# A change to a kernel

A Trainium2 kernel in raw Bass. Each change is traced through the code before it is run; then its result is given, and at the end why.

## The inputs

From the reference program:

~~~python
kernel_name = 'mk_rec_standalone_d1_rec_r8_705aee'
_drawn_inputs = setup_inputs
def setup_inputs(seed: int=0):
    np.random.seed(seed)
    _w = jnp.asarray
    def _rec_inputs():
        import jax
        import jax.numpy as jnp
        _rk = jax.random.key(seed)
        r_input = jax.random.randint(jax.random.fold_in(_rk, 1), (512, 200), 23, 149997, jnp.int32)
        return r_input
    r_input = _rec_inputs()
    def _L0_rec_setup():
        import jax, jax.numpy as jnp
        import numpy as np
        NTOKEN = 18750
        NINP = 64
        NHID = 2 * NINP
        NEDGE = 300000
        B, L = (64, 200)
        def gcn_conv(x, W, b, src, dst, n):
            h = x @ W
            deg = jnp.zeros((n,), h.dtype).at[dst].add(1.0) + 1.0
            dinv = jax.lax.rsqrt(deg)
            norm = dinv[src] * dinv[dst]
            agg = jax.ops.segment_sum(h[src] * norm[:, None], dst, num_segments=n)
            return agg + h * (dinv * dinv)[:, None] + b
        key = jax.random.key(seed)
        ks = jax.random.split(key, 8)
        def xavier(k, shape):
            scale = (2.0 / (shape[0] + shape[1])) ** 0.5
            return scale * jax.random.normal(k, shape, jnp.float32)
        emb = xavier(ks[0], (NTOKEN, NINP)).at[0].set(0.0)
        W1 = xavier(ks[1], (NINP, NHID))
        b1 = jnp.zeros((NHID,), jnp.float32)
        W2 = xavier(ks[2], (NHID, NINP))
        b2 = jnp.zeros((NINP,), jnp.float32)
        edge_index = jax.random.randint(ks[3], (2, NEDGE), 0, NTOKEN, dtype=jnp.int32).astype(jnp.int64)
        inp = jax.random.randint(ks[4], (B, L), 0, NTOKEN, dtype=jnp.int32).astype(jnp.int64)
        input_timestamp = jax.random.randint(ks[5], (B, L), 0, 37500, dtype=jnp.int32).astype(jnp.int64)
        return {'emb': emb, 'W1': W1, 'b1': b1, 'W2': W2, 'b2': b2, 'input': inp, 'input_timestamp': input_timestamp, 'edge_index': edge_index}
    _L0_rec_all = _L0_rec_setup()
    _L0_rec_in = {k: v for k, v in _L0_rec_all.items() if k in ('emb', 'W1', 'b1', 'W2', 'b2', 'input_timestamp', 'edge_index')}
    del _L0_rec_all
    return {'r_input': r_input, 'L0_rec_emb': _L0_rec_in['emb'], 'L0_rec_W1': _L0_rec_in['W1'], 'L0_rec_b1': _L0_rec_in['b1'], 'L0_rec_W2': _L0_rec_in['W2'], 'L0_rec_b2': _L0_rec_in['b2'], 'L0_rec_input_timestamp': _L0_rec_in['input_timestamp'], 'L0_rec_edge_index': _L0_rec_in['edge_index']}
def setup_inputs(seed=0):
    import zlib
    import numpy as np
    out = dict(_drawn_inputs(seed))
    spreads = {'L0_rec_b1': (0.0, 0.1), 'L0_rec_b2': (0.0, 0.1)}
    factors = {'L0_rec_emb': 8.0, 'L0_rec_W1': 8.0}
    for name, (base, spread) in spreads.items():
        noise = np.random.default_rng([zlib.crc32(name.encode()), seed]).standard_normal(out[name].shape)
        drawn = base * np.exp(spread * noise) if base else spread * noise
        out[name] = jnp.asarray(drawn.astype(out[name].dtype))
    for name, factor in factors.items():
        out[name] = (out[name] * factor).astype(out[name].dtype)
    return out
~~~

## The kernel

This version passes the check below. Parts that the changes do not touch are left out, as marked.

~~~python
# ... lines 1 to 3 stand in the diff
ALU = mybir.AluOpType
ACT = mybir.ActivationFunctionType
AX = mybir.AxisListType
F32 = mybir.dt.float32
BF16 = mybir.dt.bfloat16
I32 = mybir.dt.int32
I16 = mybir.dt.int16
P = 128
NODES, F, HID, EDGES = 18750, 64, 128, 300000
BATCH, SEQ = 512, 200
REQS = BATCH * SEQ
RT = REQS // P
LAST = NODES - 1
OG = 10
# ... lines 18 to 24 stand in the diff
PADB = BB * NBATCH
FULLB = NODES // P
TAIL = NODES - FULLB * P
PARTS = 3
ROW = PARTS * F
ARENA = 260 * ROW
CHUNKS, SB = 5, 16
COLS = (1 << SB) // P
# ... lines 33 to 41 left out
HH = 8
TT = 4
HALVES = EC // HH
HU = 6
SUP, SPE, WIN = 3, 38, 3
CELLS = BLOCKS // WIN
ST = SPE * CELLS
ZB0 = SPE * SUP
ZB = BLOCKS - ZB0
ZT, ZLAST = 18, 10
DT = (ZB - 1) * ZT + ZLAST
OV, THIRD = 48, 17
OT = 3 * SPE
ZOFF = (SPE + 1) * 512 - ZB0 * P
HIGH = SPE + 1
BT = 4
NB = -(-ST // BT)
NPAIR = -(-NB // 2)
GT = -(-ST // P)
DZ, DO = GT * P, GT * P + ZT * ZB
RING = 18
OHRING = 6
UR = 4
FREE_FROM = 24
# ... lines 66 to 78 stand in the diff
            return ctx.enter_context(nc.sbuf_tensor(name, shape, dt))
        def sem(name):
            return ctx.enter_context(nc.semaphore(name))
# ... lines 82 to 84 left out
        acc = arena[:, PADB * ROW:PADB * ROW + 2 * PADB * F].bitcast(F32)
        acc3 = acc.rearrange("p (b f) -> p b f", f=F)
# ... lines 87 to 113 left out
        src_of, beyond, o_list = k_e[:, 0:P].bitcast(I32), k_e[:, P:2 * P], k_e[:, 2 * P:3 * P]
# ... lines 115 to 117 left out
        io_r = sb("io_r", [P, RT], I32)
# ... lines 119 to 127 left out
        zring = sb("zring", [P, RING, ROW], BF16)
        zoh = sb("zoh", [P, RING, P], BF16)
        ooh = sb("ooh", [P, OHRING, SUP * P], BF16)
        res = sb("res", [P, 2, BB * F], F32)
# ... lines 132 to 146 left out
        ahead = sb("ahead", [P, 2, GT + 1], F32)
        row_f = sb("row_f", [P, GT + 1], F32)
# ... lines 149 to 155 stand in the diff
        lead_h = sb("lead_h", [P, 2, ROWS], BF16)
        tmp = sb("tmp", [P, SUP, F], F32)
# ... lines 158 to 166 left out
        rowf = sb("rowf", [P, 1], F32)
# ... lines 168 to 178 left out
        b1r = sb("b1r", [HID, P], F32)
        b2r = sb("b2r", [P, F], F32)
# ... lines 181 to 201 stand in the diff
        xoh = diff[:, 0:P // 2].bitcast(BF16)
        xends = sb("xends", [1, 2], F32)
        xends_i = sb("xends_i", [1, 2], I32)
# ... lines 205 to 207 left out
        py = [psum[2:4], psum[4:6]]
# ... lines 209 to 220 left out
        step = sem("step")
# ... lines 222 to 264 left out
        evac = sem("evac")
# ... lines 266 to 268 left out
        gathered = [sem(f"gathered{u}") for u in range(RING)]
        zmm = sem("zmm")
        z_evac = sem("z_evac")
# ... lines 272 to 282 left out
        held = sem("held")
# ... lines 284 to 295 left out
        tab1_out = [sem(f"tab1_out{n}") for n in range(UR)]
        tab_in = [sem(f"tab_in{n}") for n in range(4)]
# ... lines 298 to 310 stand in the diff
        put = [sem(f"put{q}") for q in range(QG)]
        block = ctx.enter_context(nc.Block())
        OH_STEP = 2 * HU - HU // 3
        HFREE = 8
        FREE = 2
        PIECES = [(0, 37), (37, 74), (74, 110), (110, BLOCKS)]
# ... lines 317 to 321 left out
        def cut_last():
            what, stride, src, dst, before, wide, cut = steps[-1]
# ... lines 324 to 376 left out
        def open_batch(sl):
            return CELLS * sl // BT
        def close_batch(sl):
# ... lines 380 to 385 stand in the diff
                if layer or sl not in LATE:
# ... lines 387 to 389 left out
            if layer == 0:
                for sl in LATE:
# ... lines 392 to 399 stand in the diff
                while left and given + len(now) < goal and (left[0][2] or j >= wait_until):
                    now = now + [left.pop(0)]
                    kind, blk, n = now[-1]
# ... lines 403 to 408 left out
        PLAN, MINI = zip(*(planned(layer) for layer in range(2)))
        ITEMS = [[item for now in plan for item in now] for plan in PLAN]
        FIRST_ITEM = [[sum(len(now) for now in plan[:j]) for j in range(NB + 1)] for plan in PLAN]
        NI = len(ITEMS[0])
# ... lines 413 to 415 left out
        def units_of(layer):
# ... lines 417 to 419 left out
            return sorted(((b, n, min(at, NB)) for b, n, at in units), key=lambda unit: unit[2])
        UNITS = [units_of(layer) for layer in range(2)]
# ... lines 422 to 429 stand in the diff
            return layer * len(range(u, NI, RING))
# ... lines 431 to 439 left out
        PREPARED = prep_at(GT - 1) + 6
        LIST_AT = PREPARED + 3
# ... lines 442 to 453 left out
        def _(sp):
# ... lines 455 to 488 left out
            def unit_out(layer, u, b, n):
                if layer == 0:
                    sp.wait_ge(unit_lo, u + 1)
                    sp.dma_start(table1[b * P:(b + n) * P, :].rearrange("(b p) f -> p b f", p=P),
# ... lines 493 to 504 stand in the diff
                    sp.wait_ge(rel_out, 16 * (p * 2 * BT // P + 1))
                sp.dma_start(srow[:, p % 2, :],
                             srel[p * 2 * BT:(p + 1) * 2 * BT, :].rearrange("t e -> (t e)").rearrange("(a x) -> a x", a=1)
                             .to_broadcast([P, 2 * BT * P])).then_inc(srow_in[p % 2], 16)
            rel_store(0)
            for layer in range(2):
                lag = LAG if layer == 0 else 4
                for p in range(NPAIR):
                    for j in (2 * p - 7, 2 * p - 6):
# ... lines 514 to 519 left out
                        for unit in units_at(layer, j - lag):
# ... lines 521 to 526 stand in the diff
                if layer == 0:
                    for p in range(2):
                        sources_in(1, p)
                    for n in range(UR):
                        sp.wait_ge(tab1_out[n], 16 * TAB1[n])
                    sp.wait_ge(ymm, NB + FREE)
                    sp.wait_ge(redone, 1)
# ... lines 534 to 546 stand in the diff
            pool.iota(it_y[:, 0:1], pattern=[[1, 1]], base=0, channel_multiplier=1).then_inc(iotas, 1)
            pool.iota(iorep[:, :, :], pattern=[[1, BLOCKS], [0, TT]], base=0, channel_multiplier=0,
# ... lines 549 to 554 left out
            for k in range(7, SB):
                dst, bits, q = sgn_l[:, k - 7, :], SB - 7, k - 7
# ... lines 557 to 571 left out
            def cell_rows(g):
# ... lines 573 to 576 left out
                pool.indirect_dma_start(
                    out=cell_row[:, g % 2, :], out_offset=None, in_=flat,
                    in_offset=bass.IndirectOffsetOnAxis(ap=begin[:, g:g + 1], axis=0)).then_inc(cell_in[g % 2], 16)
# ... lines 580 to 583 left out
            pool.wait_ge(begin_ready, 2)
# ... lines 585 to 590 stand in the diff
                rows_of = (table, table1)[layer]
# ... lines 592 to 594 left out
                else:
                    for n in range(UR):
                        pool.wait_ge(tab1_out[n], 16 * TAB1[n])
                between = {}
                if layer == 0:
                    for g in range(1, GT):
# ... lines 601 to 606 stand in the diff
                        what(*((g, g + 1) if what is rank_rows else (g,)))
                    if kind != "z" and not listed:
                        pool.wait_ge(o_sources, 1)
                        listed = True
                    col = n * ZB + blk if kind == "z" else ZT * ZB + n * SPE + blk
                    pool.wait_ge(zmm, layer * NI + i + 1)
# ... lines 613 to 618 stand in the diff
                with pool.If(many >= 1):
                    pool.wait_ge(x_begin, layer + 1)
                    pool.dma_start(k_a.rearrange("p (q e) -> p q e", e=P), line.rearrange("(q p) e -> p q e", p=P)).then_inc(x_keys, 16)
                    with pool.Fori(0, ALL) as t:
                        pool.wait_ge(x_idx, t + (layer * ALL + 1))
                        pool.sem_inc(held, 1)
                        pool.indirect_dma_start(
                            out=zring[:, 0, :], out_offset=None, in_=rows_of,
                            in_offset=bass.IndirectOffsetOnAxis(ap=xsrc[:, 0:1], axis=0)).then_inc(x_got[layer], 16)
                    pool.wait_ge(x_sums, layer + 1)
                    if layer == 0:
                        for n in range(UR):
                            pool.wait_ge(tab1_out[n], 16 * TAB1[n])
                        for lo, up in PIECES:
                            pool.dma_start(table1[lo * P:up * P, :].rearrange("(b p) f -> p b f", p=P),
# ... lines 634 to 675 stand in the diff
        def _(act):
# ... lines 677 to 738 left out
            for layer in range(2):
                for j in range(NB + LAG):
                    if j < NB:
                        act.wait_ge(ymm, layer * NB + j - 1 + FREE)
                        for h in range(2):
                            act.wait_ge(gmm, 2 * layer * NB + 2 * j + h + 1)
                            act.activation(grow[:, j % 2, h * 2 * ROW:(h + 1) * 2 * ROW], pg[h][:, 0:2 * ROW],
                                           ACT.Copy).then_inc(evac, 1)
                    if layer == 0 and 1 <= j < RANKED:
                        rank(EARLY + (j - 1) // 2, (j - 1) % 2)
                    if layer == 0:
                        for u, b, n in units_at(0, j - 3):
                            act.wait_ge(unit_x, u + 1)
                            if u >= UR:
                                act.wait_ge(tab1_out[u % UR], 16 * (u // UR))
                            act.activation(xpart[:, u % UR, 0:n, 0, :], acc3[:, b:b + n, :], ACT.Copy).then_inc(unit_hi, 1)
                        for u, b, n in units_at(0, j - 5):
                            act.wait_ge(unit_res, u + 1)
                            act.activation(xpart[:, u % UR, 0:n, 1, :], b3(xres[:, u % UR, 0:n * F]), ACT.Copy).then_inc(unit_mid, 1)
# ... lines 758 to 764 stand in the diff
        def _(pe):
            visits = Count(pe, "pe_visits")
            pe.sem_inc(hist_mm, HFREE)
            pe.sem_inc(ymm, FREE)
            pe.sem_inc(zmm, RING)
# ... lines 770 to 775 left out
            def count_half(bank, h, n, steps=None):
                blk = halves[h][:, P * HH:(P + BLOCKS) * HH].rearrange("p (s j t) -> p s j t", s=HH // TT, t=TT)
# ... lines 778 to 868 left out
            for layer in range(2):
# ... lines 870 to 878 left out
                def gather(j, t, k):
                    w = (j * BT + t) % CELLS
                    e = (j % 2 * BT + t) * P
                    table_to(w * WIN + k)
                    mm = pe.matmul(pg[t // 2][:, t % 2 * ROW:(t % 2 + 1) * ROW], s_oh[:, j // 2 % 2, k, e:e + P],
                                   xtab[:, (w * WIN + k) * ROW:(w * WIN + k + 1) * ROW], start=(k == 0), stop=(k == WIN - 1))
                    if t % 2 and k == WIN - 1:
                        mm.then_inc(gmm, 1)
# ... lines 887 to 893 left out
                def rows_in(item):
                    i = place[item]
                    pe.wait_ge(gathered[i % RING], 16 * (i // RING + 1 + ring_used(layer, i % RING)))
                    return i % RING
                def z_tiles(j):
                    mini = []
                    for item in PLAN[layer][j]:
                        kind, blk, n = item
# ... lines 902 to 908 stand in the diff
                            u = rows_in(item)
                            pe.matmul(pz[:, 0:ROW], zoh[:, u, :], zring[:, u, :], start=False,
                                      stop=(n == (ZT if blk < ZB - 1 else ZLAST) - 1)).then_inc(zmm, 1)
# ... lines 912 to 934 left out
                def scatter(j, t, k):
                    c = j * BT + t
                    if c >= ST:
                        return
                    sl, w = c // CELLS, c % CELLS
                    if w == 0 and k == 0:
                        own_rows(sl)
                    mm = pe.matmul(sums(sl, k), dwin[:, j % 2, t, k * P:(k + 1) * P], grow[:, j % 2, t * ROW:(t + 1) * ROW],
                                   start=False, stop=(w == CELLS - 1 and k >= 1))
                    if k == SUP - 1 and (t == BT - 1 or c == ST - 1):
                        mm.then_inc(ymm, 1)
# ... lines 946 to 949 left out
                for j in range(NB):
                    pe.wait_ge(d_ready, layer * NB + j + 1)
                    if layer == 0:
# ... lines 953 to 955 left out
                        if j == LIST_AT + LIST_STEP * 17 + 2:
                            pe.wait_ge(o_ready, 1)
                            pe.wait_ge(lanes_ready, GT)
                            pe.transpose(pt[:, 0:OT], o_list[0:OT, :], ident[0:OT, 0:OT]).then_inc(o_tr, 1)
                        if j == LIST_AT + LIST_STEP * 17 + 6:
                            pe.wait_ge(bad_ready, 1)
# ... lines 962 to 974 stand in the diff
                with pe.If(many >= 1):
# ... lines 976 to 980 left out
                    with pe.Fori(0, ALL) as t:
# ... lines 982 to 984 left out
                        pe.sem_inc(held, 1)
# ... lines 986 to 998 left out
        def _(dve):
# ... lines 1000 to 1003 left out
            def note(ins):
                at[0] += 1
                ins.then_inc(step, 1)
            def link(ins):
                at[0] += 1
                ins.then_inc(step, 1)
                dve.wait_ge(step, at[0])
# ... lines 1011 to 1120 left out
            def requests(n):
                t0, t1 = (ccol[:, q, 0:RT] for q in range(2))
                if n == 0:
                    dve.wait_ge(req_in, 16)
                    link(dve.tensor_copy(t0.bitcast(F32), req[:, :]))
                    link(dve.tensor_scalar(t1.bitcast(F32), t0.bitcast(F32), 0.0, float(NODES), ALU.is_lt, ALU.mult))
# ... lines 1127 to 1139 stand in the diff
                    if n == RND0 + 3:
                        dve.wait_ge(count_tr, 1)
# ... lines 1142 to 1251 left out
            for h in range(2):
# ... lines 1253 to 1256 left out
                link(dve.tensor_scalar(z_at[:, at_z], got_z, 15, None, ALU.logical_shift_right))
            link(dve.tensor_scalar(sidx[:, 0:ZT * ZB], sidx[:, 0:ZT * ZB], float(NODES), None, ALU.min))
# ... lines 1259 to 1264 stand in the diff
                link(dve.tensor_scalar(inside[:, GT:GT + 1], rowf[:, :], float(ZB - 1), None, ALU.is_equal))
                link(dve.tensor_scalar(bad[0:ZB, GT + 1:GT + 2], z_rows[0:ZB, ZLAST * P - 1:ZLAST * P], end[0:ZB],
                                       inside[0:ZB, GT:GT + 1], ALU.is_lt, ALU.mult))
            def prepare(j):
                for name, g in prep_steps(j):
# ... lines 1270 to 1275 stand in the diff
                    link(dve.memset(o_rows, 0.0))
                    dve.sem_inc(o_clear, 1)
# ... lines 1278 to 1308 left out
            for layer in range(2):
# ... lines 1310 to 1324 left out
                def late_out(sl):
# ... lines 1326 to 1331 left out
                    dve.tensor_tensor(rows, rows, tmp[:, :, :], ALU.add).then_inc(mini_out, 1)
# ... lines 1333 to 1341 left out
                            late_out(MINI[layer][j])
                def units_step(j):
# ... lines 1344 to 1350 stand in the diff
                            dve.wait_ge(y_evac, layer * SPE + sl + 1)
                        add = c12 if layer == 0 else b2r
# ... lines 1353 to 1358 left out
                    for u, b, n in units_at(layer, j - 2):
                        dve.wait_ge(unit_sum, u + 1)
                        dve.tensor_tensor(acc3[:, b:b + n, :], acc3[:, b:b + n, :],
                                          dinv[:, b:b + n].unsqueeze(2).to_broadcast([P, n, F]), ALU.mult).then_inc(unit_x, 1)
# ... lines 1363 to 1391 left out
                for j in range(NB):
# ... lines 1393 to 1406 left out
                    if layer and j == NB - 1:
                        dve.wait_ge(d_ready, 2 * NB)
# ... lines 1409 to 1420 stand in the diff
                    units_step(j)
                if layer == 0:
# ... lines 1423 to 1426 left out
                    link(dve.tensor_scalar(nreq[:, 1:2], nrf[:, 7:8], 1.0, None, ALU.max))
                    link(dve.tensor_scalar(nmore[:, 0:MORE], io_r[0:1, 0:MORE], 8.0, float(DONE8), ALU.mult, ALU.add))
# ... lines 1429 to 1434 stand in the diff
                        chain.add()
                        dve.max(top8[:, :], reqkey[:, :]).then_inc(x_chain, 1)
                        dve.wait_ge(x_chain, chain.value())
                        chain.add()
                        dve.match_replace(reqkey[:, :], top8[:, :], reqkey[:, :], 0.0).then_inc(x_chain, 1)
                        dve.wait_ge(x_chain, chain.value())
                        chain.add()
                        dve.tensor_copy(comp[:, bass.ds(r * 8 + DONE8, 8)], top8[:, :]).then_inc(x_chain, 1)
                        dve.wait_ge(x_chain, chain.value())
                    many = dve.value_load(flag[0:1, 0:1], min_val=0, max_val=1)
                with dve.If(many >= 1):
# ... lines 1446 to 1454 left out
                    if layer == 0:
                        for n in range(UR):
                            dve.wait_ge(tab1_out[n], 16 * TAB1[n])
# ... lines 1458 to 1464 stand in the diff
                    for c in range(CHUNKS):
                        dve.wait_ge(x_turn, layer * CHUNKS + c + 1)
                        dve.sem_inc(held, 1)
                        key = k_a[:, c * COLS:(c + 1) * COLS].bitcast(I32)
                        to = k_b[:, c * COLS:(c + 1) * COLS]
                        t0, t1, t2, t3 = (half[:, q * COLS:(q + 1) * COLS].bitcast(I32) for q in range(4))
# ... lines 1471 to 1487 left out
                    with dve.Fori(0, ALL) as t:
# ... lines 1489 to 1502 left out
                        with dve.Fori(0, s + 1) as j:
# ... lines 1504 to 1506 left out
                            dve.tensor_scalar(xoh, colf[:, :], xblk[:, bass.ds(at_blk, 1)], xdsf[:, 0:1],
                                              ALU.add, ALU.is_equal).then_inc(x_oh, 1)
# ... lines 1509 to 1515 left out
                    if layer == 0:
                        then(dve.tensor_tensor(acc3, acc3, by_root, ALU.mult))
                        for a in range(PARTS):
                            then(dve.tensor_copy(xtab4[:, :, a, :], acc3))
                            if a < PARTS - 1:
# ... lines 1521 to 1529 stand in the diff
    import concourse.bacc as bacc
    from concourse.bass_utils import run_bass_kernel_spmd
    nc = bacc.Bacc("TRN2", target_bir_lowering=False, num_devices=1)
    arrays, args = {}, []
    for name in _INS:
        a = np.ascontiguousarray(inputs[name])
        arrays["in_" + name] = a
        args.append(nc.dram_tensor("in_" + name, a.shape, mybir.dt.from_np(a.dtype), kind="ExternalInput").ap())
# ... lines 1538 to 1541 left out
~~~

## The check

Each version is built for the chip and then run in the instruction-level simulator with its race detector on. The run must end, and the outputs must be finite and agree with the reference within bounds. A version can fail by a data race, a semaphore race, a deadlock, NaN or inf, wrong values, a read of memory that it has not written, or a refusal by the build. The simulator fills memory that was never written with NaN and refuses most reads of bytes that still belong to an earlier tile.

## Change 1, to the kernel above

~~~diff
--- before.py
+++ after.py
@@ -1,3 +1,4 @@
+import math
 from contextlib import ExitStack
 import concourse.bass as bass
 from concourse import mybir
@@ -18,7 +19,7 @@
 QG = 14
 ROUND = OG * QG
 RCOLS = -(-RT // ROUND) * ROUND
-FILL = 25
+FILL = 16
 BLOCKS = -(-NODES // P)
 BB = 8
 NBATCH = 19
@@ -66,13 +67,36 @@
 RND0, RND1 = 3, 23
 DONE8 = (RND1 - RND0) * 8
 MORE = (RT - DONE8) // 8
+SLOT = 4 * P
+NROWS = SPE * SLOT
+EG, SG = 6, 2
+EARLY_COLS = EG * OG
+PER_PART, TOO_LATE = 100, 1e-4
+def slot_of(z):
+    return z + z * 37 // 256
+EMPTY = [s for s in range(SPE) if s not in [slot_of(z) for z in range(ZB)]]
+LAST_AT = slot_of(ZB - 1) * SLOT + SUP * P + LAST % P
+def key_of(row):
+    bits = ((1 << 15) - 1 - row) << 10
+    return math.ldexp(1 + bits / (1 << 23), 1) if bits < 1 << 23 else math.ldexp(1 + (bits % (1 << 23)) / (1 << 23), 1 + (bits >> 23))
+def groups_with(column):
+    for groups in range(1, SPE):
+        mean = PER_PART * (groups * SLOT - sum(s < groups for s in EMPTY) * P) / NODES
+        term = total = math.exp(-mean)
+        for n in range(1, column + 1):
+            term *= mean / n
+            total += term
+        if total < TOO_LATE:
+            return groups
+    return SPE
+GROUPS = [groups_with((q + 1) * OG - 1) for q in range(EG)]
 def gcn_program(nc, r_input, emb, w1, b1, w2, b2, edges, out):
     table = nc.dram_tensor("table", (PADB * P, ROW), BF16, kind="Internal").ap()
     srel = nc.dram_tensor("srel", (GT * P, P), I16, kind="Internal").ap()
     line = nc.dram_tensor("line", (ALL, P), F32, kind="Internal").ap()
     over = nc.dram_tensor("over", (GT * P, OV), F32, kind="Internal").ap()
     table1 = nc.dram_tensor("table1", (BLOCKS * P, ROW), BF16, kind="Internal").ap()
-    nodes = nc.dram_tensor("nodes", (NODES, F), F32, kind="Internal").ap()
+    nodes = nc.dram_tensor("nodes", (NROWS, F), F32, kind="Internal").ap()
     ctx = ExitStack()
     with ctx:
         def sb(name, shape, dt):
@@ -149,7 +173,7 @@
         row_i = sb("row_i", [P, GT + 1], I32)
         inside = sb("inside", [P, GT + 1], F32)
         begin = sb("begin", [P, GT + 1], I32)
-        bad = sb("bad", [P, GT + 3], F32)
+        bad = sb("bad", [P, GT + 4], F32)
         bad_h = sb("bad_h", [P, 1], BF16)
         flag = sb("flag", [1, 1], I32)
         lead = sb("lead", [P, 2, ROWS], I32)
@@ -181,21 +205,21 @@
         w12 = sb("w12", [P, P], F32)
         c12 = sb("c12", [P, F], F32)
         req = sb("req", [P, RT], I32)
+        eidx = sb("eidx", [P, 2, EARLY_COLS], I32)
         oidx = sb("oidx", [P, 2, ROUND], I32)
         reqkey = sb("reqkey", [P, RT], F32)
         top8 = sb("top8", [P, 8], F32)
         comp = sb("comp", [P, RCOLS], F32)
         ccol = dl[:, 0:2 * RCOLS].bitcast(I32).rearrange("p (q t) -> p q t", q=2)
         cnt = sb("cnt", [P, 1], F32)
-        nreq = sb("nreq", [1, 2], I32)
+        nreq = sb("nreq", [1, 3], I32)
         nrf = sb("nrf", [1, 8], F32)
         nmore = sb("nmore", [1, MORE + 2], F32)
         nmore_i = sb("nmore_i", [1, 1], I32)
         pbase = sb("pbase", [P, 1], F32)
         odd = sb("odd", [P, 1], F32)
         odd_i = sb("odd_i", [P, 1], I32)
-        lrow = sb("lrow", [P, F], F32)
-        fill = zring[:, :, :].rearrange("p u f -> p (u f)")[:, 0:2 * FILL * F].bitcast(F32)
+        fill = res[:, :, :].rearrange("p n f -> p (n f)")[:, 0:FILL * F]
         xblk = stepsum[:, :]
         xsrc = sb("xsrc", [P, 1], I32)
         xdsf = sb("xdsf", [P, 1], F32)
@@ -298,13 +322,11 @@
         x_sums = sem("x_sums")
         x_out = sem("x_out")
         redone = sem("redone")
-        nodes_out = sem("nodes_out")
         counts = sem("counts")
         picked = sem("picked")
         counts_in = sem("counts_in")
         count_tr = sem("count_tr")
         last_in = sem("last_in")
-        fill_ready = sem("fill_ready")
         filled = sem("filled")
         out_idx = sem("out_idx")
         round_done = sem("round_done")
@@ -380,6 +402,8 @@
             return (CELLS * (sl + 1) - 1) // BT
         LISTED, LIST_STEP, LATE_STEP = 150, 4, 25
         LATE = [sl for sl in range(SPE) if close_batch(sl) - 3 < LISTED]
+        Z_ORDER = [list(range(ZB)), [ZB - 1] + list(range(ZB - 1))]
+        Z_PLACE = [[places.index(blk) for blk in range(ZB)] for places in Z_ORDER]
         def planned(layer):
             due = {}
             for sl in range(SPE):
@@ -392,8 +416,8 @@
                     at = LISTED + 4 + LATE_STEP * LATE.index(sl)
                     late[at] = sl
                     due[at] = due.get(at, []) + [("m", sl, third) for third in range(3)]
-            left = [("z", blk, n) for blk in range(ZB) for n in range(ZT if blk < ZB - 1 else ZLAST)]
-            total, given, items, wait_until = len(left) + OT, 0, [], 10 * layer
+            left = [("z", blk, n) for blk in Z_ORDER[layer] for n in range(ZT if blk < ZB - 1 else ZLAST)]
+            total, given, items, wait_until = len(left) + OT, 0, [], 12 * layer
             for j in range(NB):
                 now = due.get(j, [])
                 goal = total * (j + 1) // NB if j < NB - 4 else total
@@ -422,8 +446,23 @@
         NU = len(UNITS[0])
         LAG = 9
         assert all(b[2] - a[2] > LAG + 1 or b[2] == NB for a, b in zip(UNITS[0], UNITS[0][UR:]))
-        NODES_OUT = sum((b < FULLB) + (b + n > FULLB) for b, n, _ in UNITS[1])
+        def stores(b, n):
+            if b < ZB0:
+                return [(b, n, b // SUP * SLOT)]
+            return [(b + i, 1, slot_of(b + i - ZB0) * SLOT + SUP * P) for i in range(n)]
+        NODE_ROWS = [part for b, n, _ in UNITS[1] for part in stores(b, n)]
+        X_ROWS = 64 + 16 * len(NODE_ROWS)
         TAB1 = [(NU - n + UR - 1) // UR for n in range(UR)]
+        LAST_UNIT = [u for u, (b, n, at) in enumerate(UNITS[1]) if b == FULLB][0]
+        def rows_out(upto, n):
+            return 16 * (TAB1[n] + sum(len(stores(b, blocks)) for b, blocks, _ in UNITS[1][n:upto:UR]))
+        def units_for(q):
+            own = [u for u, (b, n, at) in enumerate(UNITS[1]) if min(rows for _, _, rows in stores(b, n)) < GROUPS[q] * SLOT]
+            return max(own) + 1
+        UPTO = [units_for(q) for q in range(EG)]
+        STORED_AT = [UNITS[1][upto - 1][2] + 10 for upto in UPTO]
+        FILL_FROM, FILL_STEP, FILLS = 16, 2, RT // FILL
+        SCATTER_AT = 2 * (FILL_FROM + FILL_STEP * FILLS) + 16
         def units_at(layer, j):
             return [(u, b, n) for u, (b, n, at) in enumerate(UNITS[layer]) if at == j]
         def ring_used(layer, u):
@@ -493,12 +532,21 @@
                                  xpart[:, u % UR, 0:n, :, :].rearrange("p b a f -> p b (a f)")).then_inc(tab1_out[u % UR], 16)
                 else:
                     sp.wait_ge(unit_x, NU + u + 1)
-                    whole = min(n, FULLB - b)
-                    if whole:
-                        sp.dma_start(nodes[b * P:(b + whole) * P, :].rearrange("(b p) f -> p b f", p=P),
-                                     acc3[:, b:b + whole, :]).then_inc(nodes_out, 16)
-                    if whole < n:
-                        sp.dma_start(nodes[FULLB * P:NODES, :], acc3[0:TAIL, FULLB, :]).then_inc(nodes_out, 16)
+                    sp.wait_ge(tab1_out[u % UR], rows_out(u, u % UR))
+                    for b1, n1, row in stores(b, n):
+                        sp.dma_start(nodes[row:row + n1 * P, :].rearrange("(b p) f -> p b f", p=P),
+                                     acc3[:, b1:b1 + n1, :]).then_inc(tab1_out[u % UR], 16)
+            rows = out.rearrange("a b f -> (a b) f").rearrange("(p r t) f -> p r (t f)", p=P, t=FILL)
+            def fill_part(i):
+                if i == 0:
+                    for s in EMPTY:
+                        sp.dma_start(nodes[s * SLOT + SUP * P:(s + 1) * SLOT, :], acc3[:, BLOCKS, :]).then_inc(last_in, 16)
+                    sp.wait_ge(tab1_out[LAST_UNIT % UR], rows_out(LAST_UNIT + 1, LAST_UNIT % UR))
+                    sp.dma_start(fill.rearrange("p (t f) -> p t f", f=F),
+                                 nodes[LAST_AT:LAST_AT + 1, :].unsqueeze(1).to_broadcast([P, FILL, F])).then_inc(last_in, 16)
+                else:
+                    sp.wait_ge(last_in, 16 * (len(EMPTY) + 1))
+                    sp.dma_start(rows[:, i - 1, :], fill).then_inc(filled, 16)
             def sources_in(layer, p):
                 sp.wait_ge(s_ready, layer * NPAIR + max(p - 1, 0) + FREE)
                 if layer == 0:
@@ -521,6 +569,8 @@
                             unit_out(layer, *unit)
                     if layer == 0 or p >= 2:
                         sources_in(layer, p)
+                    if layer and p >= FILL_FROM and (p - FILL_FROM) % FILL_STEP == 0 and (p - FILL_FROM) // FILL_STEP <= FILLS:
+                        fill_part((p - FILL_FROM) // FILL_STEP)
                 for j in range(2 * NPAIR - 7, NB + lag + 1):
                     for unit in units_at(layer, j - lag):
                         unit_out(layer, *unit)
@@ -534,13 +584,7 @@
                     for n, (lo, up) in enumerate(PIECES):
                         sp.dma_start(xtab[:, lo * ROW:up * ROW].rearrange("p (b f) -> p b f", f=ROW),
                                      table1[lo * P:up * P, :].rearrange("(b p) f -> p b f", p=P)).then_inc(tab_in[n], 16)
-            sp.wait_ge(nodes_out, 16 * NODES_OUT)
-            sp.wait_ge(redone, 2)
-            sp.dma_start(lrow[:, :], nodes[LAST:LAST + 1, :].to_broadcast([P, F])).then_inc(last_in, 16)
-            rows = out.rearrange("a b f -> (a b) f").rearrange("(p r t) f -> p r (t f)", p=P, t=FILL)
-            sp.wait_ge(fill_ready, 1)
-            sp.dma_start(rows, fill.unsqueeze(1).to_broadcast([P, RT // FILL, FILL * F])).then_inc(filled, 16)
-            sp.wait_ge(filled, 16)
+            sp.wait_ge(filled, 16 * FILLS)
         @block.gpsimd
         def _(pool):
             pool.iota(io_r[:, :], pattern=[[1, RT]], base=0, channel_multiplier=0).then_inc(iotas, 1)
@@ -585,6 +629,26 @@
             pool.indirect_dma_start(
                 out=z_rows[0:ZB, :], out_offset=None, in_=flat,
                 in_offset=bass.IndirectOffsetOnAxis(ap=begin[0:ZB, GT:GT + 1], axis=0)).then_inc(z_in, 16)
+            result = out.rearrange("a b f -> (a b) f")
+            def early_gather(t):
+                if t == 0:
+                    pool.wait_ge(picked, 1)
+                    pool.wait_ge(last_in, 16 * (len(EMPTY) + 1))
+                if t % OG == 0:
+                    for n in range(UR):
+                        pool.wait_ge(tab1_out[n], rows_out(UPTO[t // OG], n))
+                pool.indirect_dma_start(
+                    out=acc[:, t * F:(t + 1) * F], out_offset=None, in_=nodes[0:GROUPS[t // OG] * SLOT, :],
+                    in_offset=bass.IndirectOffsetOnAxis(ap=eidx[:, 0, t:t + 1], axis=0)).then_inc(put[t // OG], 16)
+            def early_scatter(t):
+                if t == 0:
+                    pool.wait_ge(filled, 16 * FILLS)
+                if t % OG == 0:
+                    pool.wait_ge(put[t // OG], 16 * OG)
+                pool.indirect_dma_start(
+                    out=result, out_offset=bass.IndirectOffsetOnAxis(ap=eidx[:, 1, t:t + 1], axis=0),
+                    in_=acc[:, t * F:(t + 1) * F], in_offset=None,
+                    bounds_check=REQS - 1, oob_is_err=False).then_inc(put[t // OG], 16)
             rank_rows(1, 2)
             many = None
             for layer in range(2):
@@ -601,6 +665,13 @@
                         for at, what in ((prep_at(g) - 2, rank_rows), (prep_at(g) + 1, cell_rows)):
                             if what is cell_rows or g > 1:
                                 between.setdefault(FIRST_ITEM[0][max(at, 0)] + RING, []).append((what, g))
+                else:
+                    for q in range(EG):
+                        first = FIRST_ITEM[1][min(STORED_AT[q], NB)] + RING
+                        for n in range(OG):
+                            between.setdefault(min(first + 3 * n, NI), []).append((early_gather, q * OG + n))
+                    for t in range(SG * OG):
+                        between.setdefault(min(FIRST_ITEM[1][SCATTER_AT] + RING + 4 * t, NI), []).append((early_scatter, t))
                 listed = layer > 0
                 for i, (kind, blk, n) in enumerate(ITEMS[layer]):
                     for what, g in between.get(i, []):
@@ -613,6 +684,8 @@
                     pool.indirect_dma_start(
                         out=zring[:, i % RING, :], out_offset=None, in_=rows_of,
                         in_offset=bass.IndirectOffsetOnAxis(ap=sidx[:, col:col + 1], axis=0)).then_inc(gathered[i % RING], 16)
+                for what, g in between.get(NI, []):
+                    what(g)
                 if layer == 0:
                     pool.wait_ge(flag_ready, 1)
                     many = pool.value_load(flag[0:1, 0:1], min_val=0, max_val=1)
@@ -634,42 +707,59 @@
                                            xtab[:, lo * ROW:up * ROW].rearrange("p (b f) -> p b f", f=ROW)).then_inc(x_out, 16)
                         pool.wait_ge(x_out, 64)
                     else:
-                        pool.wait_ge(nodes_out, 16 * NODES_OUT)
-                        for lo, up in PIECES:
-                            up = min(up, FULLB)
-                            pool.dma_start(nodes[lo * P:up * P, :].rearrange("(b p) f -> p b f", p=P), acc3[:, lo:up, :]).then_inc(x_out, 16)
-                        pool.dma_start(nodes[FULLB * P:NODES, :], acc3[0:TAIL, FULLB, :]).then_inc(x_out, 16)
-                        pool.wait_ge(x_out, 144)
+                        for n in range(UR):
+                            pool.wait_ge(tab1_out[n], rows_out(NU, n))
+                        for b, n, rows in NODE_ROWS:
+                            pool.dma_start(nodes[rows:rows + n * P, :].rearrange("(b p) f -> p b f", p=P),
+                                           acc3[:, b:b + n, :]).then_inc(x_out, 16)
+                        pool.wait_ge(x_out, X_ROWS)
+                        pool.wait_ge(filled, 16 * FILLS)
+                        for q in range(SG):
+                            pool.wait_ge(put[q], 2 * 16 * OG)
+                        pool.dma_start(fill.rearrange("p (t f) -> p t f", f=F),
+                                       nodes[LAST_AT:LAST_AT + 1, :].unsqueeze(1).to_broadcast([P, FILL, F])).then_inc(x_out, 16)
+                        pool.wait_ge(x_out, X_ROWS + 16)
+                        pool.dma_start(result.rearrange("(p r t) f -> p r (t f)", p=P, t=FILL),
+                                       fill.unsqueeze(1).to_broadcast([P, RT // FILL, FILL * F])).then_inc(x_out, 16)
+                        pool.wait_ge(x_out, X_ROWS + 32)
                     pool.nop()
                 pool.sem_inc(redone, 1)
-            result = out.rearrange("a b f -> (a b) f")
             pool.wait_ge(counts, 1)
             most = pool.value_load(nreq[0:1, 0:1], min_val=0, max_val=RT)
             rounds = pool.value_load(nreq[0:1, 1:2], min_val=1, max_val=RCOLS // ROUND)
+            again = pool.value_load(nreq[0:1, 2:3], min_val=0, max_val=RT)
             pool.sem_inc(round_done, 1)
-            pool.wait_ge(nodes_out, 16 * NODES_OUT)
+            for n in range(UR):
+                pool.wait_ge(tab1_out[n], rows_out(NU, n))
+            pool.wait_ge(filled, 16 * FILLS)
+            for q in range(EG):
+                pool.wait_ge(put[q], 16 * OG * (2 if q < SG else 1))
             with pool.Fori(0, rounds) as r:
                 pool.wait_ge(out_idx, r + 1)
                 pool.sem_inc(held, 1)
                 for q in range(QG):
-                    with pool.If(most > r * ROUND + q * OG):
+                    with pool.If((again if q < EG else most) > r * ROUND + q * OG):
                         for t in range(q * OG, (q + 1) * OG):
                             pool.indirect_dma_start(
                                 out=acc[:, t * F:(t + 1) * F], out_offset=None, in_=nodes,
                                 in_offset=bass.IndirectOffsetOnAxis(ap=oidx[:, 0, t:t + 1], axis=0)).then_inc(gathered[q], 16)
-                pool.wait_ge(filled, 16)
-                for q in range(QG):
-                    with pool.If(most > r * ROUND + q * OG):
+                for q in range(EG):
+                    with pool.If(again > r * ROUND + q * OG):
                         pool.wait_ge(gathered[q], (r + 1) * (16 * OG) + 16 * ring_used(2, q))
                         pool.sem_inc(held, 1)
+                for q in [*range(SG, QG), *range(SG)]:
+                    with pool.If((again if q < SG else most) > r * ROUND + q * OG):
+                        if q >= EG:
+                            pool.wait_ge(gathered[q], (r + 1) * (16 * OG) + 16 * ring_used(2, q))
+                            pool.sem_inc(held, 1)
                         for t in range(q * OG, (q + 1) * OG):
                             pool.indirect_dma_start(
                                 out=result, out_offset=bass.IndirectOffsetOnAxis(ap=oidx[:, 1, t:t + 1], axis=0),
                                 in_=acc[:, t * F:(t + 1) * F], in_offset=None,
                                 bounds_check=REQS - 1, oob_is_err=False).then_inc(put[q], 16)
                 for q in range(QG):
-                    with pool.If(most > r * ROUND + q * OG):
-                        pool.wait_ge(put[q], (r + 1) * (16 * OG))
+                    with pool.If((again if q < SG else most) > r * ROUND + q * OG):
+                        pool.wait_ge(put[q], (r + 1) * (16 * OG) + 16 * OG * ((q < EG) + (q < SG)))
                         pool.sem_inc(held, 1)
                 pool.sem_inc(round_done, 1)
         @block.scalar
@@ -758,7 +848,7 @@
             act.wait_ge(counts, 1)
             rounds = act.value_load(nreq[0:1, 1:2], min_val=1, max_val=RCOLS // ROUND)
             with act.Fori(0, rounds) as r:
-                act.wait_ge(picked, 1)
+                act.wait_ge(picked, 2)
                 act.wait_ge(round_done, r + 1)
                 act.copy(oidx[:, :, :], ccol[:, :, bass.ds(r * ROUND, ROUND)]).then_inc(out_idx, 1)
         @block.tensor
@@ -902,7 +992,7 @@
                         if kind == "z":
                             if n == 0:
                                 if blk or layer:
-                                    pe.wait_ge(z_evac, layer * ZB + blk)
+                                    pe.wait_ge(z_evac, layer * ZB + Z_PLACE[layer][blk])
                                 table_to(ZB0 + blk)
                                 pe.matmul(pz[:, 0:ROW], ident_h[:, :], xtab[:, (ZB0 + blk) * ROW:(ZB0 + blk + 1) * ROW],
                                           start=True, stop=False)
@@ -962,13 +1052,15 @@
                             pe.wait_ge(o_sources, 1)
                             pe.matmul(pt[:, 0:1], ones[:, :], bad_h[:, :], start=True, stop=True).then_inc(bad_mm, 1)
                     z_tiles(j)
-                    for t in range(BT):
-                        if t % 2 == 0:
-                            pe.wait_ge(evac, 2 * layer * NB + 2 * j + t // 2 + 1 + FREE)
-                        for k in range(WIN):
-                            if j + 1 < NB:
-                                gather(j + 1, t, k)
-                            scatter(j, t, k)
+                    for h in range(2):
+                        pe.wait_ge(evac, 2 * layer * NB + 2 * j + h + 1 + FREE)
+                        if j + 1 < NB:
+                            for t in (2 * h, 2 * h + 1):
+                                for k in range(WIN):
+                                    gather(j + 1, t, k)
+                        for t in (2 * h, 2 * h + 1):
+                            for k in range(SUP):
+                                scatter(j, t, k)
                 if layer == 0:
                     pe.wait_ge(flag_ready, 1)
                     many = pe.value_load(flag[0:1, 0:1], min_val=0, max_val=1)
@@ -1127,13 +1219,27 @@
                     link(dve.tensor_tensor(t0.bitcast(F32), t0.bitcast(F32), t1.bitcast(F32), ALU.add))
                     link(dve.tensor_scalar(req[:, :], t0.bitcast(F32), 0.0, float(NODES - 1), ALU.max, ALU.min))
                 elif n == 1:
-                    link(dve.tensor_scalar(t0, io_r[:, :], -1.0, float(RT - 1 + (1 << 15)), ALU.mult, ALU.add))
-                    link(dve.tensor_scalar(t1, t0, 15, None, ALU.logical_shift_left))
-                    link(dve.tensor_tensor(t0, t1, req[:, :], ALU.bitwise_or))
+                    t2 = reqkey[:, :].bitcast(I32)
+                    link(dve.tensor_scalar(t2, req[:, :], 7, None, ALU.logical_shift_right))
+                    link(dve.tensor_scalar(t0, t2, 171.0, None, ALU.mult))
+                    link(dve.tensor_scalar(t0, t0, 9, 7, ALU.logical_shift_right, ALU.logical_shift_left))
+                    link(dve.tensor_tensor(t0, t0, req[:, :], ALU.add))
+                    link(dve.tensor_scalar(t1, t2, float(-ZB0), 0.0, ALU.add, ALU.max))
+                    link(dve.tensor_scalar(t2, t1, 37.0, None, ALU.mult))
+                    link(dve.tensor_scalar(t2, t2, 8, None, ALU.logical_shift_right))
+                    link(dve.tensor_tensor(t2, t2, t1, ALU.add))
+                    link(dve.tensor_scalar(t1, t2, 9, None, ALU.logical_shift_left))
+                    link(dve.tensor_scalar(t2, req[:, :], P - 1, None, ALU.bitwise_and))
+                    link(dve.scalar_tensor_tensor(out=t1, in0=t1, scalar=float(SUP * P), in1=t2, op0=ALU.add, op1=ALU.add))
+                    link(dve.tensor_scalar(reqkey[:, :], req[:, :], float(ZB0 * P), None, ALU.is_ge))
+                    link(dve.copy_predicated(t0.bitcast(F32), t2, t1.bitcast(F32)))
+                    link(dve.tensor_scalar(t1, t0, -1.0, float((1 << 20) + (1 << 15) - 1), ALU.mult, ALU.add))
+                    link(dve.tensor_scalar(t0, t1, 10, None, ALU.logical_shift_left))
+                    link(dve.tensor_tensor(t0, t0, io_r[:, :], ALU.bitwise_or))
                 elif n == 2:
                     link(dve.tensor_scalar(t1.bitcast(F32), req[:, :], float(LAST), None, ALU.is_lt))
                     note(dve.tensor_reduce(cnt[:, :], t1.bitcast(F32), AX.X, ALU.add))
-                    note(dve.tensor_scalar(pbase[:, :], rowf[:, :], float(RT), float(RT - 1), ALU.mult, ALU.add))
+                    note(dve.tensor_scalar(pbase[:, :], rowf[:, :], float(RT), None, ALU.mult))
                     link(dve.tensor_tensor(reqkey[:, :], t0.bitcast(F32), t1.bitcast(F32), ALU.mult))
                     dve.sem_inc(counts_in, 1)
                 elif n < RND1:
@@ -1259,6 +1365,27 @@
             dve.sem_inc(sources_ready, 1)
             link(dve.tensor_tensor(dl[:, DZ:DO].rearrange("p (n b) -> p n b", b=ZB), z_at.rearrange("p (n b) -> p n b", b=ZB),
                                    zbase[:, :].unsqueeze(1).to_broadcast([P, ZT, ZB]), ALU.subtract))
+            def places(keys_of, bits_of, to, t0, t1, bounds):
+                link(dve.tensor_scalar(to[:, 0, :], bits_of, 10, (1 << 15) - 1, ALU.logical_shift_right, ALU.bitwise_and))
+                link(dve.tensor_scalar(to[:, 0, :], to[:, 0, :], -1.0, float((1 << 15) - 1), ALU.mult, ALU.add))
+                for lo, up, rows in bounds:
+                    note(dve.tensor_scalar(to[:, 0, lo:up], to[:, 0, lo:up], float(rows - 1), None, ALU.min))
+                link(dve.tensor_scalar(t0.bitcast(I32), bits_of, 1023, None, ALU.bitwise_and))
+                link(dve.tensor_scalar(t1, t0.bitcast(I32), pbase[:, 0:1], None, ALU.add))
+                link(dve.tensor_scalar(t0, keys_of, 0.0, float(1 << 20), ALU.is_equal, ALU.mult))
+                link(dve.tensor_tensor(to[:, 1, :], t0, t1, ALU.add))
+                dve.sem_inc(picked, 1)
+            def early_checks():
+                for q in range(EG):
+                    bound_q = key_of(GROUPS[q] * SLOT - 1)
+                    of = comp[:, q * OG:(q + 1) * OG]
+                    note(dve.scalar_tensor_tensor(out=beyond[:, q * OG:(q + 1) * OG], in0=of, scalar=bound_q, in1=of,
+                                                  op0=ALU.is_lt, op1=ALU.mult))
+                dve.wait_ge(step, at[0])
+                link(dve.tensor_reduce(inside[:, 1:2], beyond[:, 0:EARLY_COLS], AX.X, ALU.max))
+                link(dve.tensor_scalar(bad[:, GT + 3:GT + 4], inside[:, 1:2], 0.0, None, ALU.is_gt))
+                link(dve.tensor_scalar(inside[0:1, 1:2], nrf[:, 0:1], float(ROUND), None, ALU.is_gt))
+                link(dve.tensor_tensor(bad[0:1, GT + 3:GT + 4], bad[0:1, GT + 3:GT + 4], inside[0:1, 1:2], ALU.max))
             def z_checks():
                 end = behind[:, GT:GT + 1].bitcast(F32)
                 link(dve.tensor_scalar(bad[0:ZB, GT:GT + 1], z_rows[0:ZB, ZT * P - 1:ZT * P], end[0:ZB], None, ALU.is_lt))
@@ -1270,6 +1397,12 @@
                     {"begin": begins, "rel": sources, "dst": targets}[name](g)
                 if j == RANKED + 1:
                     rows_by_act(EARLY, GT, 2 * GT)
+                if j == LIST_AT - 6:
+                    places(comp[:, 0:EARLY_COLS], comp[:, 0:EARLY_COLS].bitcast(I32), eidx[:, :, :],
+                           src_of[:, 0:EARLY_COLS].bitcast(F32), beyond[:, 0:EARLY_COLS],
+                           [(q * OG, (q + 1) * OG, GROUPS[q] * SLOT) for q in range(EG)])
+                if j == LIST_AT - 5:
+                    early_checks()
                 if j == LIST_AT - 4:
                     z_checks()
                 if j == LIST_AT - 3:
@@ -1344,7 +1477,7 @@
                     for u, b, n in units_at(layer, j - 1):
                         sl = b // SUP
                         if b >= ZB0:
-                            dve.wait_ge(z_evac, layer * ZB + b + n - ZB0)
+                            dve.wait_ge(z_evac, layer * ZB + Z_PLACE[layer][b + n - 1 - ZB0] + 1)
                         elif layer == 0 and sl in LATE:
                             dve.wait_ge(mini_out, LATE.index(sl) + 1)
                         else:
@@ -1409,12 +1542,7 @@
                         cb = comp[:, 0:RCOLS].bitcast(I32)
                         half_ring = WIN * BT * P
                         t0, t1 = keys[:, half_ring:half_ring + RCOLS], keys[:, 2 * ALL - RCOLS:2 * ALL]
-                        link(dve.tensor_scalar(ccol[:, 0, :], cb, (1 << 15) - 1, None, ALU.bitwise_and))
-                        link(dve.tensor_scalar(t0.bitcast(I32), cb, 15, 1023, ALU.logical_shift_right, ALU.bitwise_and))
-                        link(dve.tensor_scalar(t1, t0.bitcast(I32), -1.0, pbase[:, 0:1], ALU.mult, ALU.add))
-                        link(dve.tensor_scalar(t0, comp[:, 0:RCOLS], 0.0, float(1 << 20), ALU.is_equal, ALU.mult))
-                        link(dve.tensor_tensor(ccol[:, 1, :], t0, t1, ALU.add))
-                        dve.sem_inc(picked, 1)
+                        places(comp[:, 0:RCOLS], cb, ccol, t0, t1, [(0, RCOLS, NROWS)])
                 dve.wait_ge(ymm, (layer + 1) * NB + FREE)
                 taken_out(NB - 2, NB)
                 for j in range(NB, NB + LAG):
@@ -1429,6 +1557,7 @@
                     link(dve.tensor_scalar(nmore[:, 0:MORE], nmore[:, 0:MORE], nrf[:, 0:1], None, ALU.is_lt))
                     link(dve.tensor_reduce(nmore[:, MORE:MORE + 1], nmore[:, 0:MORE], AX.X, ALU.add))
                     link(dve.tensor_scalar(nmore_i[:, :], nmore[:, MORE:MORE + 1], 1.0, None, ALU.max))
+                    link(dve.tensor_tensor(nreq[:, 2:3], nreq[:, 0:1], flag[:, :], ALU.mult))
                     dve.sem_inc(counts, 1)
                     more = dve.value_load(nmore_i[0:1, 0:1], min_val=1, max_val=MORE)
                     with dve.Fori(0, more) as r:
@@ -1458,7 +1587,10 @@
                         for p in range(2):
                             dve.wait_ge(srow_in[p], 16 * (len(range(p, NPAIR, 2)) + 1))
                     else:
-                        dve.wait_ge(nodes_out, 16 * NODES_OUT)
+                        for n in range(UR):
+                            dve.wait_ge(tab1_out[n], rows_out(NU, n))
+                        for q in range(EG):
+                            dve.wait_ge(put[q], 16 * OG * (2 if q < SG else 1))
                     then(dve.tensor_tensor(acc3, xtab4[:, :, 0, :], xtab4[:, :, 1, :], ALU.add))
                     then(dve.tensor_tensor(acc3, acc3, xtab4[:, :, 2, :], ALU.add))
                     dve.sem_inc(x_begin, 1)
@@ -1521,9 +1653,6 @@
                                 then(dve.tensor_tensor(acc3, acc3, xtab4[:, :, a, :], ALU.subtract))
                     dve.sem_inc(x_sums, 1)
                     dve.nop()
-            dve.wait_ge(last_in, 16)
-            link(dve.tensor_copy(fill.rearrange("p (t f) -> p t f", f=F), lrow[:, :].unsqueeze(1).to_broadcast([P, FILL, F])))
-            dve.sem_inc(fill_ready, 1)
 _INS = ["r_input", "L0_rec_emb", "L0_rec_W1", "L0_rec_b1", "L0_rec_W2", "L0_rec_b2", "L0_rec_edge_index"]
 def kernel(**inputs):
     import numpy as np
~~~

### Trace

1. The hunks in order.
- `import math`; `FILL` 25 to 16; `SLOT`=512, `NROWS`=38*512=19456, `slot_of`, `EMPTY`, `LAST_AT`, `key_of`, `GROUPS`; `nodes` becomes [NROWS, F].
- `bad` one column wider; `eidx` new; `nreq` 3 wide; `lrow` removed; `fill` moves from `zring` to `res`.
- Semaphores `nodes_out` and `fill_ready` removed.
- `Z_ORDER`, `Z_PLACE`, `wait_until` 12; `stores`, `rows_out`, `UPTO`, `STORED_AT`, `SCATTER_AT`.
- SP: unit stores count on `tab1_out`; `fill_part` sends 50 fills inside layer 1.
- Pool: `early_gather`, `early_scatter`, redo stores, final rounds. Act waits `picked` 2.
- PE: `z_evac` target; gather/scatter order.
- DVE: request keys, `places`, `early_checks`, `nreq[2]`, waits; closing fill copy removed.

2. Row mapping. ZB0=114, ZB=33, BLOCKS=147. A node in block b<114 goes to sl*512+(b%3)*128+lane. `requests` computes `t2*171` shifted by 9: b=113 gives 19323>>9=37, which is 113//3. It then adds sl*128 to `req`, giving (3sl+r+sl)*128+lane, as required. For z=32: 1184>>8=4, slot 36, 36*512+384+61=18877, equal to `LAST_AT`. `EMPTY` is 7, 15, 23, 31, 37. `t2` and `reqkey` are the same bytes, so the `is_ge` mask overwrites `req & 127`; is that still needed? The preceding `scalar_tensor_tensor` has consumed it behind a `link`, and `copy_predicated` then reads the mask. Closed.

3. Keys. 2^20+2^15-1-row is below 2^24 and exact in the fp32 ALU, as the Trainium skill's VectorE page requires. Shifted by 10 it stays below 2^31, and the column below 800 fits in 10 bits. The pattern is a positive float of at least 2.0, so a larger key means a smaller row. `key_of` handles bits of 2^23 or more by exponent carry. A zero key decodes to 32767 and is clamped to rows-1; its destination gets 2^20, above `REQS - 1`, and is skipped. Column t maps to p*800+t through the new `pbase`, matching the `(p r t)` order. Closed.

4. `places` and `early_checks` are chained by `link`; the `note` operations in `places` are covered because the wait of the next `link` names the total `at[0]`, and those in `early_checks` by `dve.wait_ge(step, at[0])` before the reduction. `picked` reaches 1 for `eidx` and 2 for `ccol`; act waits for 2. A count above 140 sets the bad flag, so rounds past the first always have `again` equal to `most`. The reduction of `bad` is left out; column GT+3 is written on all partitions either way.

5. Unit stores. Each unit waits `rows_out(u, u % UR)` before adding to its semaphore, so all previous DMAs on that semaphore have landed in full. Can a Pool wait for `rows_out(UPTO, n)` be met by a later DMA's partial increments? No: the next unit on that residue is issued only after the full count. This respects the DMA page's warning about shared completion semaphores.

6. `LAST_UNIT` needs a layer-1 unit starting at block 146. `units_of` is left out. If that block were grouped with 145, the list would be empty and tracing would stop. The new order puts block 146 ten items ahead of every other z block, and the code clearly expects a separate unit; the printed lines cannot settle it.

7. Fill timing. NB=466, NPAIR=233. The z total is 32*18+10=586, plus 114 is 700. At j=12 the goal is 700*13//466=19, so the ten tiles of block 146 fit there. SP at p=16 has passed units up to at 2*16-6-4=22, so its wait for `LAST_UNIT` should find the store already issued. `fill_part(50)` is at p=116, inside the loop. All 50 writes are disjoint and are waited as a total of 800. `fill` is 16*64=1024 floats, exactly `res`. Users of `res` are left out; its shape of two eight-block batches suggests table building only.

8. Early gathers write `acc` blocks 10q to 10q+9. For q=0 the Poisson bound needs a mean of about 25 and so about 10 groups, that is blocks 0 to 29 stored; the wait on `rows_out(UPTO[0], n)` therefore frees blocks 0 to 9. For q=5 about 36 groups are stored, over blocks 50 to 59. Does the source overlap stores in flight? It is bounded by `GROUPS[q]*SLOT`, and `units_for` takes every unit with any row below that. `EMPTY` rows come before through `last_in` 16*6. Closed.

9. The empty-slot source is `acc3[:, BLOCKS, :]`, block 147 of 152. It lies inside the arena (bf16 columns 48000 to 48127 of 49920). Who writes it is left out. The nineteen batches of eight suggest that padding blocks exist, but this remains a risk of an unwritten read.

10. Deadlock by Pool blocking. A gather group sits at `FIRST_ITEM[STORED_AT]+18`, with every tile of steps before at+10 already issued. SP stores the unit in iteration p=(at+10)/2 or so, whose earlier `s_ready` waits need PE only near step at+1. Late groups fall to NI and run after the item loop. Scatter starts at step 248, while fills end at p=116, around step 232, so the tiles they need are issued. The group-1 gathers are about 15 groups, near step 194+30, before 248. Closed.

11. PE order. For half h, the `evac` wait frees `pg[h]` and covers `grow` half h. Gathers t=2h and 2h+1 run whole groups one after another in that bank, so the second `start` does not disturb an open group, in line with the PSUM page. `range(SUP)` and `range(WIN)` are both 3. `Z_PLACE` for block 146 in layer 1 is 0, so the first z tile waits ZB; block 114 waits ZB+1. Agreeing.

12. Final rounds. With `again`=0, groups 0 and 1 are fully done (put 320), and 2 to 5 scatter early rows after put 160. Groups 6 to 13 write `acc` only after all `rows_out(NU, n)`. End waits are 160*(r+1) plus 160 or 320, consistent. In the redo, DVE waits on `put` before rewriting `acc3`, and Pool refills `out` only after `filled` and the early scatters. `x_out` is 64 from layer 0, plus rows, plus 32.

13. Weighing. No printed line shows a fault. The riskiest new access is `early_gather` into live `acc`, closed by `pool.wait_ge(tab1_out[n], rows_out(UPTO[t // OG], n))`. The residue is in unseen lines: writers of `acc3` block 147, users of `res`, and the grouping in `units_of`. The forecast is a pass.

Verdict before the run: it passes the check (chance of passing: 73 in 100).

### Result

The version passed the check. It also gave the right result on a Trainium2 chip.

## Why change 1 passed

A near version failed with a data race:

~~~text
RaceCondition: Single-core race (core 0)
WRITE(oidx) without proper synchronization with prior op READ(oidx) that updates put5 to 16, but this WRITE only waited on put5 >= 0.
Prior Instruction I-7805 :  PL DMACopy out=[dt.float32@arena_set+17792:[[24960, 128], [1, 64]]] in=[dt.float32@nodes_set:[[64, 18432], [1, 64]], dt.int32@oidx_set+50:[[280, 128], [1, 1]], R[Pool_last_index_7803]] queue=qPoolDynamic mode=Copy oob_is_err=True cce_op=AluOpType.bypass single_packet=False ant_dge_precooked=False  update:S[put5]+=16
[cut]
~~~

From that version to this one:

~~~diff
--- before.py
+++ after.py
@@ -206,4 +206,5 @@
         c12 = sb("c12", [P, F], F32)
         req = sb("req", [P, RT], I32)
+        eidx = sb("eidx", [P, 2, EARLY_COLS], I32)
         oidx = sb("oidx", [P, 2, ROUND], I32)
         reqkey = sb("reqkey", [P, RT], F32)
@@ -639,5 +640,5 @@
                 pool.indirect_dma_start(
                     out=acc[:, t * F:(t + 1) * F], out_offset=None, in_=nodes[0:GROUPS[t // OG] * SLOT, :],
-                    in_offset=bass.IndirectOffsetOnAxis(ap=oidx[:, 0, t:t + 1], axis=0)).then_inc(put[t // OG], 16)
+                    in_offset=bass.IndirectOffsetOnAxis(ap=eidx[:, 0, t:t + 1], axis=0)).then_inc(put[t // OG], 16)
             def early_scatter(t):
                 if t == 0:
@@ -646,5 +647,5 @@
                     pool.wait_ge(put[t // OG], 16 * OG)
                 pool.indirect_dma_start(
-                    out=result, out_offset=bass.IndirectOffsetOnAxis(ap=oidx[:, 1, t:t + 1], axis=0),
+                    out=result, out_offset=bass.IndirectOffsetOnAxis(ap=eidx[:, 1, t:t + 1], axis=0),
                     in_=acc[:, t * F:(t + 1) * F], in_offset=None,
                     bounds_check=REQS - 1, oob_is_err=False).then_inc(put[t // OG], 16)
@@ -1398,5 +1399,5 @@
                     rows_by_act(EARLY, GT, 2 * GT)
                 if j == LIST_AT - 6:
-                    places(comp[:, 0:EARLY_COLS], comp[:, 0:EARLY_COLS].bitcast(I32), oidx[:, :, 0:EARLY_COLS],
+                    places(comp[:, 0:EARLY_COLS], comp[:, 0:EARLY_COLS].bitcast(I32), eidx[:, :, :],
                            src_of[:, 0:EARLY_COLS].bitcast(F32), beyond[:, 0:EARLY_COLS],
                            [(q * OG, (q + 1) * OG, GROUPS[q] * SLOT) for q in range(EG)])
~~~

The easiest place to break was the index list of the early gathers. `early_gather` reads it by DMA during layer 1, and `put` reports that the read has ended. In the final rounds act refills `oidx` with `act.copy(oidx[:, :, :], ...)` after `picked` and `round_done`. For the first round Pool raises `pool.sem_inc(round_done, 1)` right after its value loads, before `pool.wait_ge(put[q], ...)`, so when the flag is not set nothing there makes act wait for the gathers of group 5.

The near version kept the early indices in `oidx`. Its message names the read by I-7805 at `oidx_set+50`, column t=50, the first gather of group 5, which raises put5 to 16; the write waited only for put5 >= 0. The output was cut before the writer, so `act.copy` is the likely one. `eidx = sb("eidx", ...)` removes the shared bytes: `places` fills it once, before `picked` reaches 1, and `early_gather` and `early_scatter` read it; no printed line writes it again. Later rounds are held by the `put` waits before the closing `round_done`.

The rule comes from the message, and the Trainium skill's DMA page agrees: only the full completion count shows a DMA is done. The passing version was right in the simulator and on the chip; the near version's behaviour on a chip was not run.

The trace in hindsight. The forecast was right. Two figures are loose. By `groups_with`, `GROUPS[1]` comes to 16, where step 10 says about 15. In step 12 the end waits of groups 6 to 13 add nothing to 160*(r+1), where the step says plus 160 or 320. The pass shows that neither hid a deadlock. No step reached the deciding point: step 4 gives "`picked` reaches 1 for `eidx` and 2 for `ccol`; act waits for 2" but does not ask what act's copy into `oidx` could overwrite, nor note that `round_done` is raised before the `put` waits. Step 13 chose the `acc` write of `early_gather` instead of its index operand. Steps 6, 7 and 9 rested on left-out lines (`units_of`, users of `res`, writers of `acc3` block 147); the pass settles that the build took the grouping and that the simulator met no fault at these places."}

To carry over. When gathers move ahead of the loop that used to own their index buffer, check that the next writer of that buffer waits for the gathers' completion semaphore, or give the early gathers their own buffer.
